# Rescheduling part of the down projection from the last attention rounds into the turn between batches

A Trainium2 kernel in raw Bass, reviewed for correctness before it was run.

## The reference

~~~python
import numpy as np
import jax
import jax.numpy as jnp
def _softmax(x, axis=-1):
    return jax.nn.softmax(x, axis=axis)
def _gelu(x):
    return jax.nn.gelu(x, approximate=True)
def _silu(x):
    return jax.nn.silu(x)
def _sigmoid(x):
    return jax.nn.sigmoid(x)
def _layernorm(x, axis=-1, eps=1e-05):
    m = jnp.mean(x, axis=axis, keepdims=True)
    v = jnp.var(x, axis=axis, keepdims=True)
    return (x - m) / jnp.sqrt(v + eps)
def _scatter_add(tgt, idx, src, axis=0):
    return tgt.at[idx].add(src)
def _segment_sum(src, seg, n):
    return jax.ops.segment_sum(src, seg, n)
kernel_name = 'mk_adaln_d1_jaxref_r4_82917f'
def setup_inputs(seed: int=0):
    np.random.seed(seed)
    _w = jnp.asarray
    def _L0_attn_setup():
        import jax, jax.numpy as jnp
        import numpy as np
        B, S, DIN, DIM = (1, 1024, 256, 256)
        NH, NKV = (16, 4)
        HD = DIM // NH
        GS = NH // NKV
        key = jax.random.key(seed)
        ks = jax.random.split(key, 5)
        def w(k, shape, fan_in):
            return jax.random.normal(k, shape, jnp.float32) * fan_in ** (-0.5)
        return {'x': jax.random.normal(ks[0], (B, S, DIN), jnp.float32), 'wq': w(ks[1], (DIM, DIN), DIN), 'wk': w(ks[2], (NKV * HD, DIN), DIN), 'wv': w(ks[3], (NKV * HD, DIN), DIN), 'wo': w(ks[4], (DIM, DIM), DIM)}
    _L0_attn_in = _L0_attn_setup()
    def _L0_ffn_setup():
        import jax, jax.numpy as jnp
        import numpy as np
        HIDDEN = 256
        INTER = 1024
        key = jax.random.key(seed)
        k1, k2, k3, k4, k5 = jax.random.split(key, 5)
        hidden_states = jax.random.normal(k1, (4, 512, HIDDEN), dtype=jnp.float32)
        W1 = jax.random.normal(k2, (HIDDEN, INTER), dtype=jnp.float32) * (1.0 / np.sqrt(HIDDEN))
        b1 = jax.random.normal(k3, (INTER,), dtype=jnp.float32) * 0.02
        W2 = jax.random.normal(k4, (INTER, HIDDEN), dtype=jnp.float32) * (1.0 / np.sqrt(INTER))
        b2 = jax.random.normal(k5, (HIDDEN,), dtype=jnp.float32) * 0.02
        return {'hidden_states': hidden_states, 'W1': W1, 'b1': b1, 'W2': W2, 'b2': b2}
    _L0_ffn_in = _L0_ffn_setup()
    _L0_c = _w((lambda *s: np.random.randn(*s).astype(np.float32) * 0.05)(2, 256))
    _L0_wmod = _w((lambda *s: np.random.randn(*s).astype(np.float32) * 0.05)(256, 6 * 256) * 256 ** (-0.5))
    _d = {'L0_attn_x': _L0_attn_in['x'], 'L0_attn_wq': _L0_attn_in['wq'], 'L0_attn_wk': _L0_attn_in['wk'], 'L0_attn_wv': _L0_attn_in['wv'], 'L0_attn_wo': _L0_attn_in['wo'], 'L0_ffn_W1': _L0_ffn_in['W1'], 'L0_ffn_b1': _L0_ffn_in['b1'], 'L0_ffn_W2': _L0_ffn_in['W2'], 'L0_ffn_b2': _L0_ffn_in['b2'], 'L0_c': _L0_c, 'L0_wmod': _L0_wmod}
    _x0 = _d['L0_attn_x']
    _d['L0_attn_x'] = jax.random.normal(jax.random.fold_in(jax.random.key(seed), 1), (2, 2048, 256), dtype=_x0.dtype)
    del _x0
    return _d
def reference(L0_attn_x, L0_attn_wq, L0_attn_wk, L0_attn_wv, L0_attn_wo, L0_ffn_W1, L0_ffn_b1, L0_ffn_W2, L0_ffn_b2, L0_c, L0_wmod):
    def _L0_attn_ref(x, wq, wk, wv, wo):
        import jax, jax.numpy as jnp
        import numpy as np
        B, S, DIN, DIM = (1, 1024, 256, 256)
        NH, NKV = (16, 4)
        HD = DIM // NH
        GS = NH // NKV
        b, s, _ = x.shape
        q = (x @ wq.T).reshape(b, s, NKV, GS, HD)
        k = (x @ wk.T).reshape(b, s, NKV, HD)
        v = (x @ wv.T).reshape(b, s, NKV, HD)
        scale = jnp.asarray(HD ** 0.5, x.dtype)
        att = jnp.einsum('bsgmd,btgd->bgmst', q, k) / scale
        causal = jnp.triu(jnp.ones((s, s), bool), 1)
        att = jnp.where(causal, -jnp.inf, att)
        att = jax.nn.softmax(att, axis=-1)
        ctx = jnp.einsum('bgmst,btgd->bsgmd', att, v).reshape(b, s, DIM)
        return ctx @ wo.T
    def _L0_ffn_ref(hidden_states, W1, b1, W2, b2):
        import jax, jax.numpy as jnp
        import numpy as np
        HIDDEN = 256
        INTER = 1024
        h = jax.nn.relu(jnp.einsum('bsh,hi->bsi', hidden_states, W1) + b1)
        return jnp.einsum('bsi,ih->bsh', h, W2) + b2
    x = L0_attn_x
    mod = (_silu(L0_c) @ L0_wmod).reshape(L0_c.shape[0], 6, 1, -1)
    sa, ca, ga, sb, cb, gb = (mod[:, 0], mod[:, 1], mod[:, 2], mod[:, 3], mod[:, 4], mod[:, 5])
    ga = (2 * (ga >= 0) - 1) * jnp.maximum(jnp.abs(ga), 0.25)
    gb = (2 * (gb >= 0) - 1) * jnp.maximum(jnp.abs(gb), 0.25)
    h = _layernorm(x, axis=-1) * (1 + ca) + sa
    x = x + ga * _L0_attn_ref(h, L0_attn_wq, L0_attn_wk, L0_attn_wv, L0_attn_wo)
    h = _layernorm(x, axis=-1) * (1 + cb) + sb
    x = x + gb * _L0_ffn_ref(h, L0_ffn_W1, L0_ffn_b1, L0_ffn_W2, L0_ffn_b2)
    return x
_drawn_inputs = setup_inputs
def setup_inputs(seed=0):
    import zlib
    import numpy as np
    out = dict(_drawn_inputs(seed))
    spreads = {}
    factors = {'L0_ffn_b1': 8.0, 'L0_ffn_b2': 8.0}
    for name, (base, spread) in spreads.items():
        noise = np.random.default_rng([zlib.crc32(name.encode()), seed]).standard_normal(out[name].shape)
        drawn = base * np.exp(spread * noise) if base else spread * noise
        out[name] = jnp.asarray(drawn.astype(out[name].dtype))
    for name, factor in factors.items():
        out[name] = (out[name] * factor).astype(out[name].dtype)
    return out
~~~

## The kernel before

This version passed the check below.

Parts that the change does not touch are left out, as marked.

~~~python
from contextlib import ExitStack
import numpy as np
import concourse.bass as bass
from concourse import mybir
F32 = mybir.dt.float32
F32R = mybir.dt.float32r
BF16 = mybir.dt.bfloat16
ACT = mybir.ActivationFunctionType
ALU = mybir.AluOpType
AX_X = mybir.AxisListType.X
B, S, D = 2, 2048, 256
HEADS, GROUPS, HD = 16, 4, 16
GH = HEADS // GROUPS
INTER = 1024
EPS = 1e-5
SCALE = float(HD) ** -0.5
P = 128
CHUNK = 512
CT = CHUNK // P
CHUNKS = S // CHUNK
TILES = S // P
DH = D // P
MT = INTER // P
HALF_HEADS = HEADS // DH
Q_PARTS = (0, 0, 0, 1, 1, 2)
K_PARTS = (0, 1, 2, 0, 1, 0)
ROWS = len(Q_PARTS) * HD
SHIFT_ROWS = ROWS + 2
VW = 32
RING = 3
BEGUN = 1
DMA = 16
NEG = -3.0e38
BANKS = 8
MISC = 7
SCORE_BANKS = (0, 1, 2)
MAX_BANKS = (3, 4, 5)
OUT_BANK = 6
SPLIT = ("q", "kv", "up")
PIECES = {"q": DH, "kv": DH, "wo": 2, "up": DH, "down": MT}
LEAD = 2.8
SCALES = 6
PROBS = 3
VALUES = 1.9
XN = 1
def columns(c, j):
    return CHUNK - max(0, j - CT * c) * P
def te_time(step):
    if step[0] == "scores":
        return columns(step[1], step[3])
    if step[0] == "values":
        return 4 * columns(step[1], step[3])
    if step[0] == "fill":
        return (3 if step[1] in SPLIT else 4) * CHUNK if step[1] in PIECES else 2 * CHUNK
    return 0
# ... lines 56 to 58 left out
WINDOW = 16
HOP = 150
ROW_DMA = 2300
class Model:
# ... lines 63 to 69 left out
    def ready(self, step):
# ... lines 71 to 98 left out
        if kind == "maxrows":
            return max(self.get("neg"), self.frees[-RING] + HOP)
        if kind == "ln2":
            return self.get("wo", step[1], step[2] // 2)
        if kind in ("xn1", "xn2"):
            return self.get("rstd", kind[2], step[1])
        if kind == "middle":
            return self.get("rest", step[1], step[2], step[3])
        if kind != "fill":
            return 0
        _, what, c, n, piece = step
        when = [self.bank + HOP if piece == 0 else 0]
        if what in ("xT", "hT"):
            when.append(self.get("xn", "1" if what == "xT" else "2", c))
        elif what == "kv":
            when.append(self.get("h", "xT", c, piece))
        elif what == "v":
            when.append(self.get("vT", c))
        elif what == "oT":
            when.append(self.get("o", GROUPS * c + n))
        elif what == "ctxT":
            when.append(self.get("oT", GROUPS * c + GROUPS - 1))
        elif what == "wo":
            when.append(self.get("ctxT", c, DH - 1))
        elif what == "up" and n == 0:
            when.append(self.get("h", "hT", c, piece))
        elif what == "down" and n == 0 and piece < MT // 2:
            when.append(self.get("relu", c, 2 * piece + 1))
        return max(when)
# ... lines 128 to 133 left out
    def take(self, step):
# ... lines 135 to 159 left out
        elif kind == "maxrows":
            self.pe = max(self.pe, ready) + 60
            self.frees.append(self.on_dve(P, self.pe))
            self.done[("row", *step[1:])] = self.dve + ROW_DMA
        elif kind in ("ln1", "ln2"):
            self.on_dve(D, ready)
            if step[2] == CT - 1:
                self.done[("rstd", kind[2], step[1])] = self.on_dve(400, self.dve) + 1500
        elif kind in ("xn1", "xn2"):
            self.done[("xn", kind[2], step[1])] = self.on_act(D, ready) + HOP
            if step[2] < CT - 1:
                del self.done[("xn", kind[2], step[1])]
        elif kind == "middle":
            _, what, c, n = step
            mid = self.on_act(CHUNK, ready)
            self.pool = max(self.pool, mid + HOP) + 1225
            self.done[("stack", c, n if what == "q" else DH)] = self.pool + ROW_DMA
        elif kind == "fill":
            _, what, c, n, piece = step
            if what in SPLIT:
                cost = 650
            else:
                cost = 860 if what in PIECES else 560
            self.pe = max(self.pe, ready) + cost
            if not ends(step):
                return
            if what in ("xT", "hT"):
                self.bank = self.on_act(CHUNK, self.pe)
                self.done[("h", what, c, n)] = self.on_dve(CHUNK, self.on_act(CHUNK, self.act)) + HOP
            elif what in ("q", "kv"):
                if what == "kv":
                    self.done[("vT", c)] = self.on_act(CHUNK, self.pe) + HOP
                self.bank = self.on_dve(CHUNK, self.on_act(CHUNK, self.pe))
                self.done[("rest", what, c, n)] = self.bank
            elif what == "v":
                self.bank = self.done[("v", c)] = self.on_dve(CHUNK // 2, self.pe)
            elif what == "oT":
                self.bank = self.done[("oT", GROUPS * c + n)] = self.on_dve(300, self.on_dve(GH * CT, self.pe))
            elif what in ("ctxT", "up"):
                self.bank = self.done[("ctxT" if what == "ctxT" else "relu", c, n)] = self.on_act(CHUNK, self.pe)
            else:
                self.bank = self.done[(what, c, n)] = self.on_dve(CHUNK, self.pe)
def fit(plan):
    model, fitted = Model(), []
    model.units = [s[1:] for s in plan if s[0] == "values"]
    model.number = {u: n for n, u in enumerate(model.units)}
    stream = {"scores": 0, "values": 1, "max": 2, "negmax": 2, "maxrows": 2}
    queues = [[], [], [], []]
    for place, step in enumerate(plan):
        queues[stream.get(step[0], 3)].append((place, step))
    for q in queues:
        q.reverse()
    while any(queues):
        first = min(q[-1][0] for q in queues if q)
        _, _, q = min((max(model.ready(q[-1][1]), model.pe), q[-1][0], n) for n, q in enumerate(queues)
                      if q and q[-1][0] <= first + WINDOW)
        fitted.append(queues[q].pop()[1])
        model.take(fitted[-1])
    return fitted
def make_plan():
    def fill(what, c, count):
        return [("fill", what, c, n, p) for n in range(count) for p in range(PIECES.get(what, 1))]
    def maxima(c, g):
        return [("max", c, g, m, i, k) for m in range(GH) for i in range(CT) for k in range(c + 1)]
    def project(c):
        steps = fill("kv", c, 1) + fill("q", c, 1) + [("middle", "kv", c, 0)]
        return steps + fill("q", c, DH)[DH:] + [("middle", "q", c, 0)] + fill("v", c, 1) + [("middle", "q", c, 1)]
    def stats(kind, c):
        return [(kind, c, i) for i in range(CT)]
    rounds = [(c, g) for c in range(CHUNKS) for g in range(GROUPS)]
    units = [(c, g, j) for c, g in rounds for j in range(CT * (c + 1))]
    unit_of = {u: n for n, u in enumerate(units)}
    start = {r: unit_of[(*r, 0)] for r in rounds}
    placed = []
    def spread(steps, begin, end):
        for n, step in enumerate(steps):
            placed.append((begin + (n + 0.5) * (end - begin) / len(steps), len(placed), step))
    for u, (c, g, j) in enumerate(units):
        for h in range(GH):
            placed.append((u + h / GH, len(placed), ("scores", c, g, j, h)))
        placed.append((u + VALUES, len(placed), ("values", c, g, j)))
    for n, (c, g) in enumerate(rounds):
        begin, end = start[(c, g)], start[(c, g)] + CT * (c + 1)
        pieces = []
        if n:
            pc, pg = rounds[n - 1]
            pieces += [("fill", "oT", pc, pg, 0)]
        if c + 1 < CHUNKS:
            if g == 0:
                for i in range(CT):
                    placed.append((begin + i / CT, len(placed), ("ln1", c + 1, i)))
                    placed.append((begin + XN + i / CT, len(placed), ("xn1", c + 1, i)))
                pieces += fill("xT", c + 1, DH)
            elif g == 1:
                pieces += project(c + 1)
        if c:
            before = c - 1
            if g == 0:
                pieces += fill("ctxT", before, DH) + fill("wo", before, CT // 2)
            elif g == 1:
                for i in range(CT):
                    placed.append((begin + i / CT, len(placed), ("ln2", before, i)))
                    placed.append((begin + XN + i / CT, len(placed), ("xn2", before, i)))
                pieces += fill("hT", before, DH) + fill("up", before, MT)[:MT // 2]
            elif g == 2:
                pieces += fill("up", before, MT)[MT // 2:]
            else:
                pieces += fill("down", before, CT // 2)
        spread(pieces, begin + 1.3, end)
    due = {r: start[r] - LEAD for r in rounds[1:]}
    for r in rounds[1:]:
        placed.append((due[r], len(placed), ("negmax", *r)))
        placed.append((due[r] + 0.9, len(placed), ("maxrows", *r)))
    base = sorted(placed)
    middle, begin = [], 0
    for r in rounds[1:]:
        stop = next(n for n, (_, _, s) in enumerate(base) if s == ("negmax", *r))
        window = [s for _, _, s in base[begin:stop]]
        steps = maxima(*r)
        room = sum(te_time(s) for s in window)
        load = sum(ve_time(s) for s in steps)
        spent = asked = 0.0
        for s in window:
            while steps and (asked + ve_time(steps[0]) / 2) / load <= spent / room:
                asked += ve_time(steps[0])
                middle.append(steps.pop(0))
            middle.append(s)
            spent += te_time(s)
        middle += steps
        begin = stop
    middle += [s for _, _, s in base[begin:]]
    for n in range(SCALES):
        placed_scale = 1 + 2.3 * n
        spot = next(k for k, s in enumerate(middle) if s[0] == "scores" and unit_of[s[1:4]] >= placed_scale)
        middle.insert(spot, ("scale", n))
    middle = [("load", CHUNKS - 1), ("load_back",), ("shifts", 1)] + fit(middle)
    end = CHUNKS - 1
    maxima_0 = maxima(0, 0)
    loads = [("load", c) for c in range(CHUNKS - 1)]
    rows = [("negmax", 0, 0), ("maxrows", 0, 0)]
    intro = loads[:1] + stats("ln1", 0) + [("split", "qkv")] + fill("mod", 0, 1) + [("shifts", 0)] + stats("xn1", 0)
    intro += fill("xT", 0, DH) + loads[1:] + project(0) + fill("mod", 0, 2)[1:] + fill("gate", 0, B)
    intro += [("gates",), ("split", "up")] + maxima_0 + rows
    turn = {}
    for ahead_too in (True, False):
        def ahead(steps):
            return steps if ahead_too else []
        up, down = fill("up", end, MT), fill("down", end, CT // 2)
        steps = ahead(loads + stats("ln1", 0) + [("shifts", 0)]) + [("fill", "oT", *rounds[-1], 0)]
        steps += ahead(stats("xn1", 0)) + fill("ctxT", end, DH) + ahead(fill("xT", 0, DH)) + fill("wo", end, CT // 2)
        steps += stats("ln2", end) + ahead(project(0)) + stats("xn2", end) + fill("hT", end, DH)
        maxes = ahead(maxima_0)
        for n, piece in enumerate(up):
            steps.append(piece)
            steps += maxes[n:n + 1]
        steps += ahead(rows) + down
        turn[ahead_too] = steps
    return intro, middle + turn[True], middle + turn[False]
def ends(step):
    return step[0] == "fill" and step[4] == PIECES.get(step[1], 1) - 1
class Tally:
    def __init__(self, sections, count, base=0, chosen=None):
        self.base, self.upto, total = base, [], []
        for sec, steps in enumerate(sections):
            upto, sum_ = {}, 0
            for step in steps:
                sum_ += count(step) if count else step in chosen[sec]
                upto[step] = sum_
            self.upto.append(upto)
            total.append(sum_)
        self.intro, self.body = total[0], total[1]
    def value(self, sec, b, k):
        if sec == INTRO:
            return self.base + k
        return b * self.body + (self.intro + self.base + k)
    def before(self, sec, b):
        return self.value(sec, b, 0)
    def at(self, sec, b, step, plus=0):
        return self.value(sec, b, self.upto[sec][step] + plus)
INTRO, BODY, LAST = range(3)
GATE_STEPS = 5
def banks(sections):
    found, ring = [], (MISC,) + SCORE_BANKS
    for steps in sections:
        units = [n for n, s in enumerate(steps) if s[0] == "values"]
        here, turn = {}, 0
        for n, step in enumerate(steps):
            if step[0] == "fill" and step[:4] not in here:
                beside = units and n < units[-1]
                here[step[:4]] = MISC if beside else ring[turn % len(ring)]
                turn += not beside
        found.append(here)
    return found
def adaln_block(nc, x, w_q, w_kv, w_o, w_up, b_up, w_down, b_down, cond, w_mod, out):
    sections = make_plan()
    bank_in = banks(sections)
    units = [s[1:] for s in sections[LAST] if s[0] == "values"]
    unit_no = {u: n for n, u in enumerate(units)}
    diagonal = {u for u in units if u[2] >= CT * u[0]}
    def steps(kind, *rest):
        return lambda s: s[:1 + len(rest)] == (kind, *rest)
    def tally(select, by=1, base=0):
        return Tally(sections, lambda s: by if select(s) else 0, base)
    def last_tile(s, *kinds):
        return s[0] in kinds and s[2] == CT - 1
    def splits(s):
        return ends(s) and s[1] in ("q", "kv")
    def column(s):
        return s[3] if s[1] == "q" else DH
    fills = tally(ends, base=BEGUN)
    drains = []
    for bank in range(BANKS):
        in_bank = [{s for s in here if ends(s) and bank_in[sec][s[:4]] == bank} for sec, here in enumerate(sections)]
        drains.append(Tally(sections, None, BEGUN, in_bank))
    maxes = tally(lambda s: s[0] in ("max", "maxrows"))
    scores = tally(steps("scores"))
    frees = tally(lambda s: s[0] in ("max", "maxrows"), base=RING)
    exps = tally(steps("scores"), base=RING)
    masks = tally(lambda s: s[0] == "scores" and s[1:4] in diagonal and s[4] % 2)
    rounds = tally(lambda s: s[0] == "values" and s[3] == CT * (s[1] + 1) - 1)
    outs = tally(lambda s: s[0] == "values" and s[3] == CT * (s[1] + 1) - 1, base=BEGUN)
    negs = tally(steps("negmax"), 3)
    negrows = tally(steps("maxrows"), DMA, DMA)
    lns = tally(lambda s: last_tile(s, "ln1", "ln2"), 3)
    norms = tally(lambda s: last_tile(s, "ln1", "ln2"))
    rstds = tally(lambda s: last_tile(s, "ln1", "ln2"), 2)
    xns = tally(lambda s: last_tile(s, "xn1", "xn2"))
    projections = tally(splits)
    stacks = [tally(lambda s, n=n: splits(s) and column(s) == n, DMA * len(Q_PARTS), DMA) for n in range(DH + 1)]
    vTs = tally(lambda s: ends(s) and s[1] == "kv")
    oTs = tally(lambda s: ends(s) and s[1] == "oT")
    biases = tally(lambda s: last_tile(s, "xn2"))
    hs = tally(lambda s: ends(s) and s[1] in ("xT", "hT"))
    scaled = tally(steps("scale"))
    shifted = [tally(steps("shifts", n)) for n in range(2)]
    with ExitStack() as ctx:
        def sb(name, shape, dt=F32):
            return ctx.enter_context(nc.sbuf_tensor(name, shape, dt))
        def sem(name):
            return ctx.enter_context(nc.semaphore(name))
        psum = ctx.enter_context(nc.psum_tensor("psum", [P, BANKS, CHUNK], F32))
        wq = [sb(f"wq{n}", [P, DH, D], F32R) for n in range(2)]
        wkv = [sb(f"wkv{n}", [P, DH, P], F32R) for n in range(2)]
        wup = [sb(f"wup{n}", [P, DH, INTER], F32R) for n in range(2)]
        bup = sb("bup", [P, MT])
        wo_g = sb("wo_g", [P, DH, D])
        wdown_g = sb("wdown_g", [P, MT, D])
        bdown_g = sb("bdown_g", [P, D])
        cnd = sb("cnd", [P, DH, B])
        cnd_e = sb("cnd_e", [P, DH, B])
        cnd_r = sb("cnd_r", [P, DH, B])
# ... lines 411 to 419 left out
        mone = sb("mone", [P, DH, B])
        xs = sb("xs", [P, CHUNKS, CT, D])
        stats = sb("stats", [P, CT, 6])
        mv = sb("mv", [P, CT, 2])
        var_eps = sb("var_eps", [P, CT])
# ... lines 425 to 427 left out
        xn = sb("xn", [P, CT, D])
        hT = sb("hT", [P, DH, CHUNK])
        h_parts = [sb(f"h_part{n}", [P, DH, CHUNK], F32R) for n in range(2)]
        part = [sb(f"part{n}", [P, DH + 1, CHUNK], BF16) for n in range(3)]
# ... lines 432 to 436 left out
        scratch = sb("scratch", [P, RING, CHUNK], BF16)
        row_max = sb("row_max", [P, GH, CT, CHUNKS])
        neg_max = sb("neg_max", [P, GH, CT])
        neg_parts = sb("neg_parts", [P, 2, GH, CT], BF16)
# ... lines 441 to 444 left out
        ctx_tok = sb("ctx_tok", [P, CT, GROUPS, GH * HD])
        ctxT = sb("ctxT", [P, DH, CHUNK])
        relu = sb("relu", [P, MT, CHUNK])
        wmod = relu[:, 0:6, :].rearrange("p m n -> p (m n)").rearrange("p (k n) -> p k n", k=DH)
        gate_sign, gate_abs = relu[:, 0:B, :], relu[:, B:2 * B, :]
# ... lines 450 to 455 left out
        s_wback = sem("w_back_loaded")
        s_x = [sem(f"x_loaded{c}") for c in range(CHUNKS)]
        s_stack = [sem(f"stack_loaded{n}") for n in range(DH + 1)]
        s_negrow = sem("neg_rows_in_stack")
        s_out = [sem(f"out_stored{c}") for c in range(CHUNKS)]
        s_fill = sem("fill_ready")
        s_drained = [sem(f"bank_drained{n}") for n in range(BANKS)]
# ... lines 463 to 499 left out
        def fill_end(what, c, n):
            return ("fill", what, c, n, PIECES.get(what, 1) - 1)
        def shape_oT(bank):
            return psum[:, bank, :].rearrange("p (i m v) -> p i m v", i=CT, m=GH)
        def batch_of(sec, b, step):
            ahead = step[0] == "shifts" and step[1] == 0 or step[0] == "ln1" and step[1] == 0 \
                or step[0] == "load" and step[1] < CHUNKS - 1
            return b + 1 if sec == BODY and ahead else b
        def ring_wait(eng, semaphore, tally, sec, b, n):
            eng.wait_ge(semaphore, tally.value(sec, b, max(n + 1, RING)))
        def wait_drained(eng, sec, b, what, c, n):
            bank = bank_in[sec][("fill", what, c, n)]
            eng.wait_ge(s_drained[bank], drains[bank].at(sec, b, fill_end(what, c, n)))
        def wait_filled(eng, sec, b, step):
# ... lines 514 to 521 left out
        def _(sp):
# ... lines 523 to 526 left out
            def emit(sec, b):
                for step in sections[sec]:
                    kind = step[0]
                    if kind == "load_back":
                        sp.wait_ge(s_fill, fills.before(sec, b))
                        sp.dma_start(wo_g[:], w_o.rearrange("(k p) n -> p k n", p=P)).then_inc(s_wback, DMA)
                        sp.dma_start(bdown_g[:], b_down.partition_broadcast(P)).then_inc(s_wback, DMA)
# ... lines 534 to 558 left out
                    elif kind == "maxrows":
                        _, c, g = step
                        sp.wait_ge(s_max_free, frees.at(sec, b, step))
                        sp.dma_start(q_stack[ROWS:SHIFT_ROWS, c % 2, slices(g, GH), :],
                                     neg_rows[:]).then_inc(s_negrow, DMA)
                    elif ends(step) and step[1] == "down":
                        _, _, c, n, _ = step
                        wait_drained(sp, sec, b, "down", c, n)
                        sp.dma_start(out[bass.ds(b, 1), slices(2 * c + n, CHUNK // 2), :]
                                     .rearrange("a (t p) d -> p (a t) d", p=P),
# ... lines 569 to 572 left out
            emit(LAST, B - 1)
            for c in range(CHUNKS):
                sp.wait_ge(s_out[c], 2 * DMA * B + DMA)
        @block.gpsimd
        def _(pool):
# ... lines 578 to 583 left out
            for m in (ident, ident_b):
                nc.gpsimd.affine_select(out=m[:], in_=m[:], compare_op=ALU.not_equal, fill=1.0, base=0,
                                        pattern=[[-1, P]], channel_multiplier=1).then_inc(s_const, 1)
            nc.gpsimd.affine_select(out=causal[:, CHUNK - P:], in_=causal[:, CHUNK - P:],
                                    compare_op=ALU.is_ge, fill=NEG, base=0,
                                    pattern=[[-1, P]], channel_multiplier=1).then_inc(s_const, 1)
            nc.gpsimd.memset(values[:], 1.0).then_inc(s_const, 1)
# ... lines 591 to 599 left out
            def emit(sec, b):
                for step in sections[sec]:
                    kind = step[0]
                    if last_tile(step, "ln1", "ln2"):
                        pool.wait_ge(s_var, norms.at(sec, b, step))
                        nc.gpsimd.tensor_tensor(rstd[:], var_eps[:], mhalf[:], ALU.pow).then_inc(s_rstd, 1)
                        pool.wait_ge(s_rstd, rstds.at(sec, b, step, -1))
                        nc.gpsimd.tensor_tensor(shift[:], neg_mean[:], rstd[:], ALU.mult).then_inc(s_rstd, 1)
                    elif last_tile(step, "xn2"):
                        c = step[1]
                        pool.wait_ge(s_xn, xns.at(sec, b, step))
# ... lines 611 to 615 left out
                    elif kind == "scale":
# ... lines 617 to 627 left out
                        else:
                            k = slices(n - 2, MT // (SCALES - 2))
                            nc.gpsimd.tensor_tensor(wdown_g[:, k, :], wdown_g[:, k, :],
                                                    gb.to_broadcast([P, MT // (SCALES - 2), D]),
                                                    ALU.mult).then_inc(s_scaled, 1)
                    elif kind == "gates":
# ... lines 634 to 652 left out
                    elif kind == "scores" and step[1:4] in diagonal and step[4] % 2:
# ... lines 654 to 656 left out
                        p = probs[:, u % PROBS, h - 1:h + 1, first:first + P]
                        nc.gpsimd.affine_select(out=p, in_=p, compare_op=ALU.is_ge, fill=0.0, base=0,
                                                pattern=[[0, 2], [1, P]],
                                                channel_multiplier=-1).then_inc(s_masked, 1)
# ... lines 661 to 665 left out
        def _(act):
# ... lines 667 to 678 left out
            def emit(sec, b):
                for step in sections[sec]:
                    kind = step[0]
                    if kind == "scores":
# ... lines 683 to 688 left out
                        nc.scalar.activation(probs[:, u % PROBS, h, first:], psum[:, SCORE_BANKS[n % RING], first:],
                                             ACT.Exp, scale=SCALE).then_inc(s_exp, 1)
                    elif kind in ("xn1", "xn2"):
                        _, c, i = step
                        if i == 0:
# ... lines 694 to 714 left out
                    src, done = psum[:, bank, :], s_drained[bank]
                    if what in ("xT", "hT"):
                        norm = ("xT", "hT").index(what)
                        if c == 0:
                            act.wait_ge(s_shifts[norm], shifted[norm].at(sec, b, ("shifts", norm)))
                        wait_filled(act, sec, b, step)
                        nc.scalar.activation(hT[:, n, :], src, ACT.Identity, scale=shifts[:, norm, DH + n:DH + n + 1],
                                             bias=shifts[:, norm, n:n + 1]).then_inc(done, 1)
                        wait_drained(act, sec, b, what, c, n)
                        nc.scalar.activation(h_parts[0][:, n, :], hT[:, n, :], ACT.Copy).then_inc(s_h_hi, 1)
                    elif what == "q":
                        split_high(sec, b, step, n)
                    elif what == "kv":
                        wait_filled(act, sec, b, step)
                        nc.scalar.activation(vT[:], psum[0:P // 2, bank, :], ACT.Copy).then_inc(s_vT, 1)
                        split_high(sec, b, step, DH)
                    elif what == "ctxT":
                        wait_filled(act, sec, b, step)
                        nc.scalar.activation(ctxT[:, n, :], src, ACT.Copy).then_inc(done, 1)
                    elif what == "gate":
                        wait_filled(act, sec, b, step)
# ... lines 736 to 744 left out
        def _(dve):
# ... lines 746 to 748 left out
            def emit(sec, b):
                for step in sections[sec]:
# ... lines 751 to 775 left out
                    elif kind == "maxrows":
# ... lines 777 to 780 left out
                        nc.vector.tensor_copy(neg_rows[:], psum[:].bitcast(BF16)[0:2 * GH * CT, MAX_BANKS[n % RING], 0:P])\
                            .then_inc(s_max_free, 1)
                    elif kind in ("ln1", "ln2"):
                        _, c, i = step
                        if kind == "ln1":
                            dve.wait_ge(s_x[c], DMA * batch_of(sec, b, step) + DMA)
                        else:
                            wait_drained(dve, sec, b, "wo", c, i // 2)
                        last = nc.vector.bn_stats(stats[:, i, :], xs[:, c, i, :])
                        if i == CT - 1:
                            last.then_inc(s_ln, 1)
                            wait_apart(dve, s_ln, lns.at(sec, b, step, -2))
                            for t in range(CT):
                                last = nc.vector.bn_aggr(mv[:, t, :], stats[:, t, :])
                            last.then_inc(s_ln, 1)
                            dve.wait_ge(s_ln, lns.at(sec, b, step, -1))
# ... lines 797 to 803 left out
                    elif kind == "shifts":
# ... lines 805 to 807 left out
                        elif norm == 0:
                            wait_drained(dve, sec, b, "xT", CHUNKS - 1, DH - 1)
                        else:
                            bank = bank_in[BODY][("fill", "hT", CHUNKS - 1, DH - 1)]
                            dve.wait_ge(s_drained[bank], drains[bank].before(sec, b))
                        dve.sem_inc(s_apart, 1)
                        nc.vector.tensor_copy(shifts[:, norm, :].unsqueeze(2),
# ... lines 815 to 838 left out
                    elif what == "oT":
# ... lines 840 to 843 left out
                        nc.vector.tensor_tensor(ctx_tok[:, :, n, :].rearrange("p i (m d) -> p i m d", m=GH),
                                                o[:, :, :, 0:HD],
                                                inv_sum[:].unsqueeze(3).to_broadcast([P, CT, GH, HD]),
                                                ALU.mult).then_inc(done, 1)
                    elif what in ("xT", "hT"):
                        dve.wait_ge(s_h_hi, hs.at(sec, b, step))
                        nc.vector.tensor_tensor(h_parts[1][:, n, :], hT[:, n, :], h_parts[0][:, n, :].bitcast(F32),
                                                ALU.subtract).then_inc(s_h, 1)
                    elif what in ("wo", "down"):
                        if what == "down":
                            dve.wait_ge(s_bias, biases.at(sec, b, ("xn2", c, CT - 1)))
                        wait_filled(dve, sec, b, step)
                        to = xs[:, c, slices(n, 2), :]
# ... lines 857 to 863 left out
        def _(pe):
# ... lines 865 to 869 left out
            def emit(sec, b):
                for step in sections[sec]:
                    kind = step[0]
                    if kind == "scores":
# ... lines 874 to 876 left out
                        if n == 0:
                            for bank in SCORE_BANKS:
                                pe.wait_ge(s_drained[bank], drains[bank].before(sec, b))
                        if j == 0 and h == 0:
                            pe.wait_ge(s_negrow, negrows.before(sec, b) if c == g == 0
                                       else negrows.at(sec, b, ("maxrows", c, g)))
                        ring_wait(pe, s_exp, scores, sec, b, n)
# ... lines 884 to 886 left out
                    elif kind == "values":
# ... lines 888 to 893 left out
                        elif u == 0:
                            pe.wait_ge(s_drained[MISC], drains[MISC].before(sec, b))
                        pe.wait_ge(s_exp, exps.at(sec, b, ("scores", c, g, j, GH - 1)))
                        if (c, g, j) in diagonal:
# ... lines 898 to 905 left out
                    elif kind == "max":
# ... lines 907 to 909 left out
                        if (m, i, k) == (0, 0, 0) and g in (0, GROUPS // DH):
                            half = g // (GROUPS // DH)
                            for what, n_, col in (("q", half, half), ("kv", 0, DH)):
                                pe.wait_ge(s_stack[col], stacks[col].before(sec, b) if c == 0 and g
                                           else stacks[col].at(sec, b, fill_end(what, c, n_)))
                        ring_wait(pe, s_max_free, maxes, sec, b, n)
# ... lines 916 to 919 left out
                    elif kind == "maxrows":
# ... lines 921 to 924 left out
                        nc.tensor.transpose(psum[:].bitcast(BF16)[0:2 * GH * CT, MAX_BANKS[n % RING], 0:P],
                                            neg_parts[:].rearrange("p a m i -> p (a m i)"),
                                            ident_b[:]).then_inc(s_max_ready, 1)
                    if kind != "fill":
                        continue
                    _, what, c, n, piece = step
# ... lines 931 to 941 left out
                    elif what == "gate":
                        pe.wait_ge(s_rep, 1)
                        for col, which in enumerate((2, 5)):
                            for k in range(DH):
                                last = nc.tensor.matmul(to[:, slices(col, D)], silu_rep[:, k, n, :],
                                                        wmod[:, k, slices(which, D)],
                                                        start=(k == 0), stop=(k == DH - 1))
                    elif what in ("xT", "hT"):
                        pe.wait_ge(s_xn, xns.at(sec, b, ("xn1" if what == "xT" else "xn2", c, CT - 1)))
                        for i in range(CT):
                            last = nc.tensor.transpose(to[:, slices(i)], xn[:, i, slices(n)], ident[:])
                    elif what in ("q", "kv"):
                        if what == "kv":
                            pe.wait_ge(s_h, hs.at(sec, b, fill_end("xT", c, piece)))
                        if what == "kv" and sec == INTRO:
                            pe.wait_ge(s_w, 2)
# ... lines 958 to 964 left out
                    elif what == "oT":
                        pe.wait_ge(s_o, outs.value(sec, b, GROUPS * c + n + 1))
                        for i in range(CT):
                            last = nc.tensor.transpose(to[:, slices(i)], o_sb[:, slices(i)], ident[:])
                    elif what == "ctxT":
                        wait_drained(pe, sec, b, "oT", c, GROUPS - 1)
                        for i in range(CT):
                            last = nc.tensor.transpose(to[:, slices(i)],
                                                       ctx_tok[:, i].rearrange("p g d -> p (g d)")[:, slices(n)],
                                                       ident[:])
                    elif what == "wo":
                        if c == 0 and n == 0 and piece == 0:
                            pe.wait_ge(s_scaled, scaled.at(sec, b, ("scale", 0)))
                        for k in range(DH):
                            if n == 0 and piece == 0:
                                wait_drained(pe, sec, b, "ctxT", c, k)
                            last = nc.tensor.matmul(to[:, slices(piece, D)], ctxT[:, k, slices(2 * n + piece)],
                                                    wo_g[:, k, :], start=(k == 0), stop=(k == DH - 1))
                    elif what == "up":
                        if n == 0:
                            pe.wait_ge(s_h, hs.at(sec, b, fill_end("hT", c, piece)))
                            pe.wait_ge(s_w, 3)
                        last = split_product(to, [w[:, piece, slices(n)] for w in wup],
                                             [h[:, piece, :] for h in h_parts], piece == 0, piece == DH - 1)
                    elif what == "down":
                        if c == 0 and n == 0 and piece == 0:
                            pe.wait_ge(s_scaled, scaled.at(sec, b, ("scale", SCALES - 1)))
                        i, quarter = divmod(piece, MT // 2)
                        for k in range(2 * quarter, 2 * quarter + 2):
                            if n == i == 0:
                                wait_drained(pe, sec, b, "up", c, k)
                            last = nc.tensor.matmul(to[:, slices(i, D)], relu[:, k, slices(2 * n + i)],
                                                    wdown_g[:, k, :], start=(k == 0), stop=(k == MT - 1))
                    if ends(step):
                        last.then_inc(s_fill, 1)
# ... lines 1000 to 1003 left out
def kernel(L0_attn_x, L0_attn_wq, L0_attn_wk, L0_attn_wv, L0_attn_wo, L0_ffn_W1, L0_ffn_b1, L0_ffn_W2, L0_ffn_b2,
# ... lines 1005 to 1012 left out
    arrays = {
        "x": np.asarray(L0_attn_x), "w_q": w_q, "w_kv": w_kv, "w_o": np.asarray(L0_attn_wo).T,
        "w_up": np.asarray(L0_ffn_W1), "b_up": np.asarray(L0_ffn_b1).reshape(MT, P).T,
        "w_down": np.asarray(L0_ffn_W2), "b_down": np.asarray(L0_ffn_b2),
        "cond": np.asarray(L0_c).T, "w_mod": np.asarray(L0_wmod),
# ... lines 1018 to 1020 left out
    args = [nc.dram_tensor(name, a.shape, mybir.dt.from_np(a.dtype), kind="ExternalInput").ap()
            for name, a in arrays.items()]
    out = nc.dram_tensor("out", (B, S, D), F32, kind="ExternalOutput").ap()
# ... lines 1024 to 1027 left out
~~~

## The change

The last round of a batch is crowded, while the tensor engine idles in the turn after it, waiting on normalisation chains. The change leaves the first output half of chunk 2's down projection in the last round and moves the second half into the turn. With a following batch it runs beside the first normalisation of that batch. In the last batch it fills the gap while chunk 3's second normalisation is computed.

~~~diff
--- before.py
+++ after.py
@@ -263,9 +263,9 @@
                 pieces += fill("hT", before, DH) + fill("up", before, MT)[:MT // 2]
             elif g == 2:
                 pieces += fill("up", before, MT)[MT // 2:]
             else:
-                pieces += fill("down", before, CT // 2)
+                pieces += fill("down", before, CT // 2)[:2 * MT if c + 1 < CHUNKS else MT]
         spread(pieces, begin + 1.3, end)
     due = {r: start[r] - LEAD for r in rounds[1:]}
     for r in rounds[1:]:
         placed.append((due[r], len(placed), ("negmax", *r)))
@@ -304,11 +304,13 @@
     for ahead_too in (True, False):
         def ahead(steps):
             return steps if ahead_too else []
         up, down = fill("up", end, MT), fill("down", end, CT // 2)
+        kept = fill("down", end - 1, CT // 2)[MT:]
         steps = ahead(loads + stats("ln1", 0) + [("shifts", 0)]) + [("fill", "oT", *rounds[-1], 0)]
-        steps += ahead(stats("xn1", 0)) + fill("ctxT", end, DH) + ahead(fill("xT", 0, DH)) + fill("wo", end, CT // 2)
-        steps += stats("ln2", end) + ahead(project(0)) + stats("xn2", end) + fill("hT", end, DH)
+        steps += ahead(stats("xn1", 0) + kept) + fill("ctxT", end, DH) + ahead(fill("xT", 0, DH))
+        steps += fill("wo", end, CT // 2) + stats("ln2", end) + (project(0) if ahead_too else kept)
+        steps += stats("xn2", end) + fill("hT", end, DH)
         maxes = ahead(maxima_0)
         for n, piece in enumerate(up):
             steps.append(piece)
             steps += maxes[n:n + 1]
~~~

## The check

The check is the build for the chip, then a run in the instruction-level simulator with its race detector on. The run must end, and the outputs must be finite and agree with the reference within bounds. The ways it can end:

A. it passes
B. a data race: two accesses to the same memory (SBUF, PSUM or DRAM) that nothing orders, a PSUM bank conflict among them
C. a semaphore race: a wait that different increments can meet, or an increment or clear that is not ordered with a wait and can change what the wait sees
D. deadlock or hang: instructions wait on each other for ever, whether the build finds the cycle, the simulator stops, or the run times out
E. NaN or inf turns up in an output or on the way
F. wrong values: finite, but they differ from the reference by more than the check allows
G. a read of memory that was never written or still holds another tile's data, or an access out of bounds
H. the build refuses the kernel: no space, an operand or instruction that the hardware rules do not allow, or a check of the builder such as low-precision accumulation
I. the chip stops the program with an error

## The review, before the run

**What moves.** `fill("down", 2, CT // 2)` is 2 × 8 = 16 pieces. For `c == 3`, `[:MT]` keeps the eight of `n = 0`, and `kept` is the eight of `n = 1`. Each piece occurs once per section, so `fills` and the store count keep their per-batch totals. The cut falls between two accumulation groups. The order of steps is what changes.

**Chunk 2 of `xs`, and the SP queue (least trusted).** SP walks `sections[sec]` in order. It issues the output store at `ends(step) and step[1] == "down"`, after `wait_drained(sp, sec, b, "down", c, n)`. The turn with a next batch starts with `ahead(loads + stats("ln1", 0) + ...)`, where `loads` is `("load", 0..2)`. `kept` comes later, after `stats("xn1", 0)`.

So `("load", 2)` for batch b+1 now stands before the second store of chunk 2 for batch b. Before the change, both stores of chunk 2 were in the middle part, ahead of the loads.

The load overwrites `xs[:, 2]`, so it must wait for chunk 2's stores. The per-chunk `s_out[c]` exists for that. Its final wait, `2 * DMA * B + DMA`, shows a base of 16 and two stores of 16 per batch. `batch_of` maps this load to b+1. The load branch is not shown, but the matching wait is `2 * DMA * batch + DMA`.

With b = 0 in BODY:
- needed by `("load", 2)`: 2·16·1 + 16 = 48;
- available: 16 base + 16 from `n = 0` = 32;
- the missing 16 comes from the `n = 1` store, later in SP's own stream.

The Trainium skill's DMA page says that semaphore waits for a DMA happen on the issuing sequencer, so SP cannot pass the wait to reach that store. It blocks for ever. PE and DVE can still finish `kept`, because `ln1` of chunk 0 only needs load 0. Later work that needs SP's DMAs, such as the stack rows and `maxrows`, then starves.

If the load did not wait for both stores, it would race with DVE's update of `xs[:, 2, 2:4]` and with the later store. If the load were issued from another engine, the cycle could vanish. However, SP is the visible DMA issuer and `load_back` is in its chain.

**LAST section.** It has no next-batch loads. `kept` follows `ln2`, and its store precedes the final `s_out` waits. This order is sound.

**`relu`.** `kept` reads chunk 2's activations. Chunk 3's `up`, which overwrites them, still follows `kept` in both turns. The wait on `up` drains sits at `n == i == 0`, already passed in the middle part.

**PSUM banks.** `banks` gives steps after the last values step a bank from the ring (7, 0, 1, 2). In the BODY turn `oT` takes 7 and `kept` takes 0. PE has already waited for every exp of the last unit at `exps.at(..., GH - 1)` before the final values step, so score bank 0 has been read out. The `drains` tallies are rebuilt from the new map. The next section's first scores wait for `drains[bank].before`.

**Weights.** `load_back` waits for `fills.before(sec, b)`, which includes `kept` of the preceding section. `wdown_g` is therefore not reloaded early, and the scale steps ran long before.

**`xn` and bias.** `kept` touches neither `xn` nor `hT`. Its `s_bias` wait refers to chunk 2's `xn2`, which was done earlier.

**Tally keys.** `fill_end("down", 2, 1)` still exists in BODY and LAST, so no lookup is lost. `fit` only sees the middle part, and nothing in its shown `ready` code waits for the moved group.

**Numerics, shapes, dtypes.** These are unchanged, with the same matmuls and `start`/`stop` flags.

Chances: A 5%, B 4%, C 1%, D 86%, E 0.5%, F 2%, G 0.5%, H 0.5%, I 0.5%.

Forecast: D

## The result

The version deadlocked.

~~~text
DeadlockException: Deadlock detected!
simulate(): machine quiescent with 13 timeline(s) still parked — deadlock:
  core 0 I-12913: parked on SemWait { wait: SyncWait { sync_type: semaphore, id: 110, ant_name: Some("stack_loaded0"), wait_mode: sem_ge_imm, wait_value: Some(496), wait_reg: None }, receive_overhead_ns: 12 }
  core 0 I-246: parked on SemWait { wait: SyncWait { sync_type: semaphore, id: 116, ant_name: Some("out_stored2"), wait_mode: sem_ge_imm, wait_value: Some(48), wait_reg: None }, receive_overhead_ns: 0 }
  core 0 I-3001: parked on SemWait { wait: SyncWait { sync_type: semaphore, id: 118, ant_name: Some("fill_ready"), wait_mode: sem_ge_imm, wait_value: Some(106), wait_reg: None }, receive_overhead_ns: 8 }
  core 0 I-3003: parked on DeviceAcquire { device: Engine { engine: Activation, component: WAIT_STAGE }, role: OTHER, parts: DeviceParts { mask: 65535, mode: 0 } }
  core 0 I-3005: parked on DeviceAcquire { device: Engine { engine: Activation, component: WAIT_STAGE }, role: OTHER, parts: DeviceParts { mask: 65535, mode: 0 } }
  core 0 I-3007: parked on DeviceAcquire { device: Engine { engine: Activation, component: WAIT_STAGE }, role: OTHER, parts: DeviceParts { mask: 65535, mode: 0 } }
  core 0 I-3009: parked on DeviceAcquire { device: Engine { engine: Activation, component: WAIT_STAGE }, role: OTHER, parts: DeviceParts { mask: 65535, mode: 0 } }
  core 0 I-3011: parked on DeviceAcquire { device: Engine { engine: Activation, component: WAIT_STAGE }, role: OTHER, parts: DeviceParts { mask: 65535, mode: 0 } }
  core 0 I-3013: parked on DeviceAcquire { device: Engine { engine: Activation, component: WAIT_STAGE }, role: OTHER, parts: DeviceParts { mask: 65535, mode: 0 } }
  core 0 I-3015: parked on DeviceAcquire { device: Engine { engine: Activation, component: WAIT_STAGE }, role: OTHER, parts: DeviceParts { mask: 65535, mode: 0 } }
  core 0 I-3016: parked on DeviceAcquire { device: Engine { engine: Activation, component: WAIT_STAGE }, role: OTHER, parts: DeviceParts { mask: 65535, mode: 0 } }
  core 0 I-6602: parked on SemWait { wait: SyncWait { sync_type: semaphore, id: 127, ant_name: Some("max_scores_ready"), wait_mode: sem_ge_imm, wait_value: Some(657), wait_reg: None }, receive_overhead_ns: 11 }
  core 0 I-937: parked on SemWait { wait: SyncWait { sync_type: semaphore, id: 131, ant_name: Some("exp_done"), wait_mode: sem_ge_imm, wait_value: Some(645), wait_reg: None }, receive_overhead_ns: 8 }
  Core 0: SP waits for an instruction of its own.
  The program has branches, so an instruction said to be still to come may never run.
[cut]
~~~

## The repair

A later version passed the same check. Against the failing version:

~~~diff
--- before.py
+++ after.py
@@ -33,18 +33,19 @@
 NEG = -3.0e38
 BANKS = 8
 MISC = 7
 SCORE_BANKS = (0, 1, 2)
 MAX_BANKS = (3, 4, 5)
 OUT_BANK = 6
 SPLIT = ("q", "kv", "up")
 PIECES = {"q": DH, "kv": DH, "wo": 2, "up": DH, "down": MT}
 LEAD = 2.8
+AHEAD = CHUNKS - 2
 SCALES = 6
 PROBS = 3
 VALUES = 1.9
 XN = 1
 def columns(c, j):
     return CHUNK - max(0, j - CT * c) * P
 def te_time(step):
     if step[0] == "scores":
         return columns(step[1], step[3])
@@ -286,22 +287,22 @@
             middle.append(s)
             spent += te_time(s)
         middle += steps
         begin = stop
     middle += [s for _, _, s in base[begin:]]
     for n in range(SCALES):
         placed_scale = 1 + 2.3 * n
         spot = next(k for k, s in enumerate(middle) if s[0] == "scores" and unit_of[s[1:4]] >= placed_scale)
         middle.insert(spot, ("scale", n))
-    middle = [("load", CHUNKS - 1), ("load_back",), ("shifts", 1)] + fit(middle)
+    middle = [("load", c) for c in range(AHEAD, CHUNKS)] + [("load_back",), ("shifts", 1)] + fit(middle)
     end = CHUNKS - 1
     maxima_0 = maxima(0, 0)
-    loads = [("load", c) for c in range(CHUNKS - 1)]
+    loads = [("load", c) for c in range(AHEAD)]
     rows = [("negmax", 0, 0), ("maxrows", 0, 0)]
     intro = loads[:1] + stats("ln1", 0) + [("split", "qkv")] + fill("mod", 0, 1) + [("shifts", 0)] + stats("xn1", 0)
     intro += fill("xT", 0, DH) + loads[1:] + project(0) + fill("mod", 0, 2)[1:] + fill("gate", 0, B)
     intro += [("gates",), ("split", "up")] + maxima_0 + rows
     turn = {}
     for ahead_too in (True, False):
         def ahead(steps):
             return steps if ahead_too else []
         up, down = fill("up", end, MT), fill("down", end, CT // 2)
@@ -499,19 +500,19 @@
             return max(0, j - CT * c) * P
         def slices(m, n=P):
             return slice(m * n, (m + 1) * n)
         def fill_end(what, c, n):
             return ("fill", what, c, n, PIECES.get(what, 1) - 1)
         def shape_oT(bank):
             return psum[:, bank, :].rearrange("p (i m v) -> p i m v", i=CT, m=GH)
         def batch_of(sec, b, step):
             ahead = step[0] == "shifts" and step[1] == 0 or step[0] == "ln1" and step[1] == 0 \
-                or step[0] == "load" and step[1] < CHUNKS - 1
+                or step[0] == "load" and step[1] < AHEAD
             return b + 1 if sec == BODY and ahead else b
         def ring_wait(eng, semaphore, tally, sec, b, n):
             eng.wait_ge(semaphore, tally.value(sec, b, max(n + 1, RING)))
         def wait_drained(eng, sec, b, what, c, n):
             bank = bank_in[sec][("fill", what, c, n)]
             eng.wait_ge(s_drained[bank], drains[bank].at(sec, b, fill_end(what, c, n)))
         def wait_filled(eng, sec, b, step):
             eng.wait_ge(s_fill, fills.at(sec, b, step))
         def wait_apart(eng, semaphore, value):
~~~

## Which parts matter

Each of these was run through the same check:

- only the part of the repair at lines 42 to 42 (from `SCALES = 6`) of the failing version: deadlocked, as before
- the repair without its part at lines 295 to 298 (from `middle = [("load", CHUNKS - 1), ("load_back",), ("shifts", 1)] + fit(m`) of the failing version: failed with a data race ("RaceCondition: Single-core race (core 0) / READ(xs) without proper synchronization with prior op WRITE(xs) that updates x_loaded2 to 32, but this READ only waited on x_loaded2 >= 16. The prior op is SDMA packets on HWDGE queue of SP (qSPDynamicHW) engines 0,1,2,3,4,5,6,7,8,9,10,11,12,13,14,15 (#106 on engine 0). / Prior Instruction I-246 :  SP DMACopy wait:S[out_stored2]>=16 out=[dt.float32@xs_set+2048:[[4096, 128], [256, 4], [1, 256]]] in=[dt.float32@x_set+262144:[[256, 128], [32768, 4], [1, 256]]] queue=qSPDynamicHW mode=Copy oob_is_err=True cce_op=Alu")
- the repair without its part at lines 508 to 508 (from `or step[0] == "load" and step[1] < CHUNKS - 1`) of the failing version: deadlocked, as before

## Why

**The fault.** Two pieces of code conflict.

- The change moves `kept = fill("down", end - 1, CT // 2)[MT:]`, the second half of chunk 2's down projection, out of the middle part and into the turn.
- In the turn with a next batch, the steps begin with `ahead(loads + stats("ln1", 0) + [("shifts", 0)])`. There `loads = [("load", c) for c in range(CHUNKS - 1)]`, so it includes `("load", 2)`. `kept` comes only after `stats("xn1", 0)`.

SP walks this list in order. In BODY the order is: chunk 2's `n = 0` store (middle part), then `("load", 0)`, `("load", 1)`, `("load", 2)`, and later chunk 2's `n = 1` store. The load is the waiter. The only increment it lacks belongs to a DMA that SP has not reached.

**The numbers.** Each `s_out[c]` has a base of 16 and gains 16 per store, as `2 * DMA * B + DMA` shows. `batch_of` sends `("load", 2)` in BODY to `b + 1`. For b = 0 the wait is 2·16·1 + 16 = 48, while base plus one store is 32. The tool prints I-246 parked on `out_stored2` at 48, and says "SP waits for an instruction of its own."

**The other waiters follow from this.**

- `stack_loaded0` at 496 is 16 + 5·96: one column-0 split in the intro and four in BODY. The fifth is the turn's `project(0)`. This is PE's wait before the first step of `maxima_0`.
- `max_scores_ready` at 657 is 17 + 639 + 1, which is that same first step. PE has not issued it.
- `fill_ready` at 106 is base 1, intro 10, middle 80, and the fifteenth fill of the turn, which is the first `up`. PE stops after its piece 0, because a max step follows each piece.
- `exp_done` at 645 is 3 + 640 + 2, the first mask of the next batch.

`kept` is the second fill of the turn, so PE had passed it. The result existed, but its store was never issued. The branch that issues the stack DMAs is not printed. ACT and Pool stand past `project(0)` in step order, which leaves SP as the likely issuer.

**The repair.** With `AHEAD = CHUNKS - 2`, the turn's `loads` holds chunks 0 and 1 only. `("load", 2)` joins `("load", 3)` at the head of the middle part. `batch_of` no longer counts it as ahead.

The load in BODY with b = 0 then needs 16, the base. The load in LAST with b = 1 needs 48, and SP has issued both stores of batch 0's chunk 2 before it. This cures the fault: the wait keeps its strength, and the store now precedes it in SP's stream.

**What the parts show.**

- The constant alone deadlocks, since nothing uses it. It is only a name for the bound.
- Without lines 295 to 298, the load stays in the turn but counts as the current batch. It waits for 16 only, rereads old rows, and the detector reports a race on `xs`.
- Without line 508, it deadlocks. The load now stands at the head of BODY and still asks for 48, before either store.

So the placement and the batch number must change together. The `middle` and `loads` lines were not run apart from each other. Moving `kept` ahead of the loads was not run.

## On a chip

It would hang on a chip as well: the Trainium skill's page "DMA: Bandwidth & Descriptors" says a DMA's semaphore wait happens on the issuing sequencer before dispatch, so SP would never reach the store that satisfies its own wait. This rests on that page and on the order of steps in the code; no run on a chip is shown.

## The review in hindsight

The review was right and named the mechanism. The deciding step was to read SP's stream in the new order: `("load", 2)` "now stands before the second store of chunk 2 for batch b". It then counted 48 needed against 32 available, and the tool printed that 48.

The load branch was not printed. The review rebuilt its wait from the final `2 * DMA * B + DMA` and from `batch_of`. The race run of the partial repair supports the formula: with batch 0 the same load waits for 16.

Its prediction that PE and DVE would finish `kept` and then starve for stack rows also holds. The parked values 496, 657 and 106 place PE just after the first piece of `up`. No real flaw stands out.

## What to carry to other kernels

When a step moves in a schedule that several engines walk, rebuild the order for every engine that acts on it, including the queue that only stores its result. For each wait on a semaphore that the same engine's later DMA raises, write the needed and available counts at that point in the stream. If a load's place moves across a batch or trip boundary, change the batch or trip it is counted under together with it: here one without the other gave either a deadlock or a race.
